# A change to a kernel

A Trainium2 kernel in raw Bass. Each change is traced through the code before it is run; then its result is given, and at the end why.

## The inputs

From the reference program:

~~~python
kernel_name = 'mk_dlrm_tower_d1_rec_r8_60fe41'
~~~

The reference program's inputs, by name, type and shape:

~~~text
dense_ctx: float32 [512, 16]
ids: int32 [512, 32]
tbl_0: float32 [12500, 64]
tbl_1: float32 [12500, 64]
tbl_2: float32 [12500, 64]
tbl_3: float32 [125000, 64]
tbl_4: float32 [1000, 64]
tbl_5: float32 [12500, 64]
tbl_6: float32 [1250, 64]
tbl_7: float32 [1000, 64]
tbl_8: float32 [1250, 64]
tbl_9: float32 [1250, 64]
tbl_10: float32 [12500, 64]
tbl_11: float32 [1000, 64]
tbl_12: float32 [1250, 64]
tbl_13: float32 [125000, 64]
tbl_14: float32 [125000, 64]
tbl_15: float32 [1000, 64]
tbl_16: float32 [1000, 64]
tbl_17: float32 [12500, 64]
tbl_18: float32 [12500, 64]
tbl_19: float32 [1000, 64]
tbl_20: float32 [12500, 64]
tbl_21: float32 [1000, 64]
tbl_22: float32 [1250, 64]
tbl_23: float32 [1000, 64]
tbl_24: float32 [1250, 64]
tbl_25: float32 [1250, 64]
tbl_26: float32 [1250, 64]
tbl_27: float32 [1000, 64]
tbl_28: float32 [1000, 64]
tbl_29: float32 [1250, 64]
tbl_30: float32 [1000, 64]
tbl_31: float32 [1000, 64]
W_top1: float32 [272, 512]
b_top1: float32 [512]
W_top2: float32 [512, 256]
b_top2: float32 [256]
W_top3: float32 [256, 1]
L0_rec_kernel: float32 [64, 496, 64]
L0_rec_W: float32 [256, 496]
L0_rec_b: float32 [256]
~~~

## The kernel

This version passes the check below.

~~~python
from contextlib import ExitStack
import concourse.bass as bass
from concourse import mybir
FIELDS, DIM = 32, 64
PAIRS = FIELDS * (FIELDS - 1) // 2
PAIR_SPLIT = 4
PBLOCK = PAIRS // PAIR_SPLIT
BATCH, ROWS = 512, 128
TILES = BATCH // ROWS
STEPS = TILES // 2
D1, CTX, H1, H2 = 256, 16, 512, 256
GROUP = 4
GROUPS = FIELDS // GROUP
MIXED_FROM = 4
SPLIT_FIELDS = [j for j in range(FIELDS) if j // GROUP >= MIXED_FROM and j % GROUP >= GROUP // 2]
WHOLE_FIELDS = [j for j in range(1, FIELDS) if j not in SPLIT_FIELDS]
MIXED_GROUPS = GROUPS - MIXED_FROM
ACT_SHARE = 0.42
POOL_UNITS = ()
GATHERS = 4
GATHER_AT = (0, 1, 2, 3, 4, 5, 6, 7)
POOL_LEVELS = (32, 16, 8)
POOL_LAG = 5
KCHUNK = 16 * DIM
ROWS_LAG = 1
RAW_BUFFERS = 3
def first_column(j):
    return sum(k for k in WHOLE_FIELDS if k < j and k % 2 == j % 2) * DIM
def first_split_column(j):
    return sum(k for k in SPLIT_FIELDS if k < j) * DIM
KCOLS = max(first_column(j) + j * DIM for j in WHOLE_FIELDS)
KCHUNKS = -(-KCOLS // KCHUNK)
SPLIT_COLS = first_split_column(FIELDS)
def cut_units():
    order = []
    for group in range(GROUPS):
        kinds = [], []
        for j in range(max(1, group * GROUP), (group + 1) * GROUP):
            parts = 1 if j <= 16 else 2 if j < FIELDS - 2 else 3
            edges = [j * c // parts for c in range(parts + 1)]
            kinds[j in SPLIT_FIELDS].extend((j, a, b - a) for a, b in zip(edges, edges[1:]))
        for c in range(max(map(len, kinds))):
            order += [kind[c] for kind in kinds if c < len(kind)]
    return order
UNITS_OF = cut_units()
UNITS = len(UNITS_OF)
SEED = 2 * UNITS
T_BUFFERS = 3
PRODUCT_BUFFERS = 6
assert UNITS % T_BUFFERS == 0 and UNITS % PRODUCT_BUFFERS == 0
TAIL_STAGES = 5
TAIL_AFTER = (14, 20, 26, 32, 38)
def act_pairs(u):
    return 0 if u in POOL_UNITS else max(1, round(UNITS_OF[u][2] * ACT_SHARE))
def sums_behind(u):
    own = [u - 1] if u > 1 and u - 1 not in POOL_UNITS else []
    pooled = [u - POOL_LAG] if u - POOL_LAG in POOL_UNITS else []
    return own + pooled + ([u] if u == UNITS - 1 else [])
DVE_ORDER = [v for u in range(UNITS) for v in sums_behind(u)]
ACT_ORDER = [u for u in range(UNITS) if u not in POOL_UNITS]
assert sorted(DVE_ORDER) == list(range(1, UNITS)) and POOL_LAG < PRODUCT_BUFFERS
def summed(order, u):
    if u < 0:
        return summed(order, u + UNITS) - len(order)
    while u >= 0 and u not in order:
        u -= 1
    return order.index(u) + 1 if u >= 0 else 0
def begins_group(u):
    group = UNITS_OF[u][0] // GROUP
    return group if u == 0 or UNITS_OF[u - 1][0] // GROUP != group else None
def units_through(group):
    if group < 0:
        return units_through(group + GROUPS) - UNITS
    return sum(j // GROUP <= group for j, *_ in UNITS_OF)
SPLIT_AT = {4 + 3 * c: j for c, j in enumerate(SPLIT_FIELDS)}
LOAD_RAW_AT = 2
def build(nc, tables, ids, k_cols, k_twice, w_pairs, b_pairs, ctx_t, w1, b1, w2, b2, w3, y):
    f32, f32r, i32 = mybir.dt.float32, mybir.dt.float32r, mybir.dt.int32
    ALU, ACT, AX = mybir.AluOpType, mybir.ActivationFunctionType, mybir.AxisListType
    ctx = ExitStack()
    with ctx:
        def sb(name, shape, dt=f32):
            return ctx.enter_context(nc.sbuf_tensor(name, shape, dt))
        def sem(name):
            return ctx.enter_context(nc.semaphore(name))
        k_sb = sb("k_sb", [128, KCOLS])
        ids_sb = sb("ids_sb", [ROWS, TILES + 1, FIELDS], i32)
        rows_id = [sb(f"rows_id{h}", [ROWS, FIELDS], i32) for h in range(2)]
        emb = [sb(f"emb{h}", [ROWS, FIELDS * DIM]) for h in range(2)]
        emb_t = [[sb(f"emb_t{s}{p}", [128, GROUP // 2 * ROWS]) for p in range(2)] for s in range(2)]
        emb_parts = [[sb(f"emb_parts{s}{p}", [128, 2, ROWS], f32r) for p in range(2)] for s in range(2)]
        k_raw = [sb(f"k_raw{r}", [128, (FIELDS - 1) * DIM]) for r in range(RAW_BUFFERS)]
        k_split = sb("k_split", [128, SPLIT_COLS], f32r)
        product = [sb(f"product{g}", [ROWS, 16, DIM]) for g in range(PRODUCT_BUFFERS)]
        pij = [sb(f"pij{h}", [ROWS, PAIRS]) for h in range(2)]
        pij_t = sb("pij_t", [PBLOCK, PAIR_SPLIT, ROWS])
        z_t = sb("z_t", [128, D1 // 128, ROWS])
        h1_t = sb("h1_t", [128, H1 // 128, ROWS])
        h2_t = sb("h2_t", [128, H2 // 128, ROWS])
        y_row = sb("y_row", [1, ROWS + BATCH])
        ident = sb("ident", [128, 128])
        w_pairs_sb = sb("w_pairs_sb", [PBLOCK, PAIR_SPLIT, D1])
        b_pairs_sb = sb("b_pairs_sb", [128, D1 // 128])
        ctx_sb = sb("ctx_sb", [CTX, ROWS + BATCH])
        w1z_sb = sb("w1z_sb", [128, D1 // 128, H1])
        w1c_sb = sb("w1c_sb", [CTX, H1])
        b1_sb = sb("b1_sb", [128, H1 // 128])
        w2_sb = sb("w2_sb", [128, H1 // 128, H2])
        b2_sb = sb("b2_sb", [128, H2 // 128])
        w3_sb = sb("w3_sb", [128, H2 // 128])
        t_ps = [ctx.enter_context(nc.psum_tensor(f"t_ps{p}", [ROWS, 16, DIM], f32))
                for p in range(T_BUFFERS)]
        emb_ps = ctx.enter_context(nc.psum_tensor("emb_ps", [128, 512], f32))
        tail_ps = ctx.enter_context(nc.psum_tensor("tail_ps", [128, 512], f32))
        ids_loaded = sem("ids_loaded")
        ids_copied = sem("ids_copied")
        gathered = [[sem(f"gathered{h}_{g}") for g in range(GROUPS)] for h in range(2)]
        k_loaded = [sem(f"k_loaded{c}") for c in range(KCHUNKS)]
        raw_loaded = [sem(f"raw_loaded{r}") for r in range(RAW_BUFFERS)]
        k_hi_ready = sem("k_hi_ready")
        k_split_ready = sem("k_split_ready")
        pool_added = sem("pool_added")
        weights_loaded = sem("weights_loaded")
        zeroed = sem("zeroed")
        ident_ready = sem("ident_ready")
        emb_in_psum = sem("emb_in_psum")
        emb_copied = sem("emb_copied")
        emb_split = sem("emb_split")
        rows_doubled = [sem(f"rows_doubled{s}") for s in range(2)]
        t_ready = sem("t_ready")
        product_ready = sem("product_ready")
        act_summed = sem("act_summed")
        dve_summed = sem("dve_summed")
        tail_mm = sem("tail_mm")
        tail_out = sem("tail_out")
        y_stored = sem("y_stored")
        gathers_begun = sem("gathers_begun")
        WEIGHTS = [(w_pairs_sb[:, :, :], w_pairs), (b_pairs_sb[:, :], b_pairs),
                   (w1z_sb[:, :, :], w1[0:D1, :].rearrange("(c p) o -> p c o", p=128)),
                   (ctx_sb[:, :], ctx_t), (w1c_sb[:, :], w1[D1:D1 + CTX, :]), (b1_sb[:, :], b1),
                   (w2_sb[:, :, :], w2.rearrange("(c p) o -> p c o", p=128)),
                   (b2_sb[:, :], b2), (w3_sb[:, :], w3)]
        block = ctx.enter_context(nc.Block())
        @block.sync
        def _(sp):
            sp.dma_start(ids_sb[:, 0:TILES, :], ids.rearrange("(t b) f -> b t f", b=ROWS)).then_inc(ids_loaded, 16)
            for c in range(KCHUNKS):
                if c >= 1:
                    sp.wait_ge(gathered[0][min(c - 1, GROUPS - 2)], 16 * GROUP)
                cols = slice(c * KCHUNK, min((c + 1) * KCHUNK, KCOLS))
                sp.dma_start(k_sb[:, cols], k_cols[:, cols]).then_inc(k_loaded[c], 16)
            sp.wait_ge(gathered[0][GROUPS - 2], 16 * GROUP)
            for to, of in WEIGHTS:
                sp.dma_start(to, of).then_inc(weights_loaded, 16)
            with sp.Fori(0, STEPS) as step:
                for h in range(2):
                    for c in range(MIXED_GROUPS):
                        slot = (MIXED_FROM + c) % 2
                        sp.wait_ge(emb_split, SEED + (step * 2 + h) * MIXED_GROUPS + c + 1)
                        for p in range(2):
                            own, other = slice(p * DIM, (p + 1) * DIM), slice((1 - p) * DIM, (2 - p) * DIM)
                            parts = emb_parts[slot][p]
                            sp.dma_start(parts[other, :, :].bitcast(f32), parts[own, :, :].bitcast(f32))\
                              .then_inc(rows_doubled[slot], 16)
            sp.wait_ge(tail_out, SEED + (TILES + 1) * TAIL_STAGES)
            sp.dma_start(y, y_row[:, ROWS:ROWS + BATCH]).then_inc(y_stored, 16)
            sp.wait_ge(y_stored, 16)
        @block.gpsimd
        def _(pool):
            pool.memset(ident[:, :], 0.0).then_inc(ident_ready, 1)
            pool.wait_ge(ident_ready, 1)
            pool.affine_select(out=ident[:, :], in_=ident[:, :], compare_op=ALU.not_equal, fill=1.0,
                               base=0, pattern=[[-1, 128]], channel_multiplier=1).then_inc(ident_ready, 1)
            pool.wait_ge(ids_loaded, 16)
            def begin_gathers(step, h):
                pool.wait_ge(product_ready, SEED + (step * 2 + h - 1) * UNITS)
                pool.tensor_copy(rows_id[h][:, :], ids_sb[:, bass.ds(step * 2 + h, 1), :]
                                 if not isinstance(step, int) else ids_sb[:, step * 2 + h, :])\
                    .then_inc(ids_copied, 1)
                pool.wait_ge(ids_copied, step * 2 + h + 1)
                pool.sem_inc(gathers_begun, 1)
            def gather(h, fields):
                for f in fields:
                    pool.indirect_dma_start(
                        emb[h][:, f * DIM:(f + 1) * DIM], None, tables[f],
                        bass.IndirectOffsetOnAxis(rows_id[h][:, f:f + 1], 0),
                    ).then_inc(gathered[h][f // GROUP], 16)
            def add_products(step, h, u):
                tile, n = step * 2 + h, UNITS_OF[u][2]
                pool.wait_ge(product_ready, SEED + tile * UNITS + u + 1)
                for c, left in enumerate(POOL_LEVELS):
                    begun = (tile * len(POOL_UNITS) + POOL_UNITS.index(u)) * len(POOL_LEVELS) + c
                    terms = product[u % PRODUCT_BUFFERS]
                    if c > 0:
                        pool.wait_ge(pool_added, begun)
                    pool.tensor_tensor(terms[:, 0:n, 0:left], terms[:, 0:n, 0:left],
                                       terms[:, 0:n, left:2 * left], ALU.add).then_inc(pool_added, 1)
            begin_gathers(0, 0)
            gather(0, range(FIELDS))
            with pool.Fori(0, STEPS) as step:
                for h in range(2):
                    if h == 0:
                        begin_gathers(step, 1)
                    else:
                        with pool.If(step < STEPS - 1):
                            begin_gathers(step + 1, 0)
                    for u in range(UNITS):
                        if u in GATHER_AT:
                            c = GATHER_AT.index(u) * GATHERS
                            if h == 0:
                                gather(1, range(c, c + GATHERS))
                            else:
                                with pool.If(step < STEPS - 1):
                                    gather(0, range(c, c + GATHERS))
                        if u in POOL_UNITS:
                            add_products(step, h, u)
        @block.tensor
        def _(pe):
            pe.wait_ge(ident_ready, 2)
            pe.wait_ge(zeroed, 5)
            def transpose_rows(step, h, group):
                pe.wait_ge(emb_copied, SEED + (step * 2 + h) * GROUPS + group)
                splits = max(0, group - MIXED_FROM)
                pe.wait_ge(emb_split, SEED + (step * 2 + h) * MIXED_GROUPS + splits)
                pe.wait_ge(gathered[h][group], (step + 1) * 16 * GROUP)
                for m in range(GROUP // 2):
                    at = (group * GROUP + 2 * m) * DIM
                    done = pe.transpose(emb_ps[:, m * ROWS:(m + 1) * ROWS], emb[h][:, at:at + 2 * DIM], ident[:, :])
                done.then_inc(emb_in_psum, 1)
            def tail(tile, before, stage):
                pe.wait_ge(tail_out, SEED + tile * TAIL_STAGES + stage)
                if stage == 0:
                    pe.wait_ge(dve_summed, SEED + tile * len(DVE_ORDER))
                    pe.wait_ge(act_summed, SEED + tile * len(ACT_ORDER))
                    for c in range(PAIR_SPLIT):
                        done = pe.transpose(tail_ps[0:PBLOCK, c * ROWS:(c + 1) * ROWS],
                                            pij[before][:, c * PBLOCK:(c + 1) * PBLOCK], ident[:, :])
                if stage == 1:
                    pe.wait_ge(weights_loaded, 16 * len(WEIGHTS))
                    for o in range(D1 // 128):
                        for c in range(PAIR_SPLIT):
                            done = pe.matmul(tail_ps[:, o * ROWS:(o + 1) * ROWS],
                                             w_pairs_sb[:, c, o * 128:(o + 1) * 128], pij_t[:, c, :],
                                             start=c == 0, stop=c == PAIR_SPLIT - 1)
                if stage == 2:
                    for o in range(H1 // 128):
                        for c in range(D1 // 128):
                            pe.matmul(tail_ps[:, o * ROWS:(o + 1) * ROWS],
                                      w1z_sb[:, c, o * 128:(o + 1) * 128], z_t[:, c, :],
                                      start=c == 0, stop=False)
                        done = pe.matmul(tail_ps[:, o * ROWS:(o + 1) * ROWS],
                                         w1c_sb[:, o * 128:(o + 1) * 128],
                                         ctx_sb[:, bass.ds(tile * ROWS, ROWS)],
                                         start=False, stop=True)
                if stage == 3:
                    for o in range(H2 // 128):
                        for c in range(H1 // 128):
                            done = pe.matmul(tail_ps[:, o * ROWS:(o + 1) * ROWS],
                                             w2_sb[:, c, o * 128:(o + 1) * 128], h1_t[:, c, :],
                                             start=c == 0, stop=c == H1 // 128 - 1)
                if stage == 4:
                    for c in range(H2 // 128):
                        done = pe.matmul(tail_ps[0:1, 0:ROWS], w3_sb[:, c:c + 1], h2_t[:, c, :],
                                         start=c == 0, stop=c == H2 // 128 - 1)
                done.then_inc(tail_mm, 1)
            transpose_rows(0, 0, 0)
            with pe.Fori(0, STEPS) as step:
                for h in range(2):
                    for u, (j, i0, n) in enumerate(UNITS_OF):
                        group = begins_group(u)
                        if group is not None:
                            if group + 1 < GROUPS:
                                transpose_rows(step, h, group + 1)
                            elif h == 0:
                                transpose_rows(step, 1, 0)
                            else:
                                with pe.If(step < STEPS - 1):
                                    transpose_rows(step + 1, 0, 0)
                            pe.wait_ge(emb_copied, SEED + (step * 2 + h) * GROUPS + group + 1)
                            if group >= MIXED_FROM:
                                before = (group - MIXED_FROM) // 2
                                pe.wait_ge(rows_doubled[group % 2],
                                           ((step * 2 + h) * MIXED_GROUPS // 2 + before + 1) * 32)
                        pe.wait_ge(product_ready, SEED + (step * 2 + h) * UNITS + u + 1 - T_BUFFERS)
                        banks = [(a, min(8, n - a)) for a in range(0, n, 8)]
                        place = j % GROUP // 2
                        if j in WHOLE_FIELDS:
                            at = first_column(j) + i0 * DIM
                            for c in range(at // KCHUNK, (at + n * DIM - 1) // KCHUNK + 1):
                                pe.wait_ge(k_loaded[c], 16)
                            for a, w in banks:
                                done = pe.matmul(t_ps[u % T_BUFFERS][:, a:a + w, :],
                                                 emb_t[j // GROUP % 2][j % 2][:, place * ROWS:(place + 1) * ROWS],
                                                 k_sb[:, at + a * DIM:at + (a + w) * DIM],
                                                 start=True, stop=True)
                        else:
                            at = first_split_column(j) + i0 * DIM
                            pe.wait_ge(k_split_ready, SPLIT_FIELDS.index(j) + 1)
                            for part in range(2):
                                for a, w in banks:
                                    done = pe.matmul(t_ps[u % T_BUFFERS][:, a:a + w, :],
                                                     emb_parts[j // GROUP % 2][j % 2][:, part, :],
                                                     k_split[:, at + a * DIM:at + (a + w) * DIM],
                                                     start=part == 0, stop=part == 1)
                        done.then_inc(t_ready, 1)
                        if u in TAIL_AFTER:
                            tail(step * 2 + h, 1 - h, TAIL_AFTER.index(u))
            for stage in range(TAIL_STAGES):
                tail(TILES, 1, stage)
        @block.vector
        def _(dve):
            for s in range(2):
                for p in range(2):
                    dve.memset(emb_t[s][p][(1 - p) * DIM:(2 - p) * DIM, :], 0.0).then_inc(zeroed, 1)
            dve.memset(pij[1][:, :], 0.0).then_inc(zeroed, 1)
            def sum_products(step, h, u):
                j, i0, n = UNITS_OF[u]
                tile, n = step * 2 + h, n - act_pairs(u)
                terms = product[u % PRODUCT_BUFFERS][:, 0:n, :]
                if u in POOL_UNITS:
                    done = (tile * len(POOL_UNITS) + POOL_UNITS.index(u) + 1) * len(POOL_LEVELS)
                    dve.wait_ge(pool_added, done)
                    terms = product[u % PRODUCT_BUFFERS][:, 0:n, 0:POOL_LEVELS[-1]]
                dve.wait_ge(product_ready, SEED + tile * UNITS + u + 1)
                q = j * (j - 1) // 2 + i0
                dve.tensor_reduce(pij[h][:, q:q + n], terms, AX.X, ALU.add).then_inc(dve_summed, 1)
            def split_kernel(j):
                c, at = SPLIT_FIELDS.index(j), first_split_column(j)
                dve.wait_ge(k_hi_ready, c + 1)
                low = k_split[DIM:2 * DIM, at:at + j * DIM]
                dve.tensor_tensor(low, k_raw[c % RAW_BUFFERS][DIM:2 * DIM, 0:j * DIM],
                                  low.bitcast(f32), ALU.subtract).then_inc(k_split_ready, 1)
            def split_rows(step, h, group):
                dve.wait_ge(emb_copied, SEED + (step * 2 + h) * GROUPS + group + 1)
                for p in range(2):
                    parts, own = emb_parts[group % 2][p], slice(p * DIM, (p + 1) * DIM)
                    done = dve.tensor_tensor(parts[own, 1, :], emb_ps[own, ROWS:2 * ROWS],
                                             parts[own, 0, :].bitcast(f32), ALU.subtract)
                done.then_inc(emb_split, 1)
            with dve.Fori(0, STEPS) as step:
                for h in range(2):
                    dve.wait_ge(tail_mm, SEED + (step * 2 + h - 1) * TAIL_STAGES + 1)
                    for u, (j, i0, n) in enumerate(UNITS_OF):
                        tile, before = step * 2 + h, u - PRODUCT_BUFFERS
                        dve.wait_ge(t_ready, SEED + tile * UNITS + u + 1)
                        dve.wait_ge(act_summed, SEED + tile * len(ACT_ORDER) + summed(ACT_ORDER, before))
                        dve.wait_ge(dve_summed, SEED + tile * len(DVE_ORDER) + summed(DVE_ORDER, before))
                        dve.tensor_tensor(
                            product[u % PRODUCT_BUFFERS][:, 0:n, :], t_ps[u % T_BUFFERS][:, 0:n, :],
                            emb[h][:, i0 * DIM:(i0 + n) * DIM].rearrange("p (i e) -> p i e", e=DIM),
                            ALU.mult).then_inc(product_ready, 1)
                        group = begins_group(u - ROWS_LAG) if u >= ROWS_LAG else None
                        if group is not None and MIXED_FROM <= group + 1 < GROUPS:
                            split_rows(step, h, group + 1)
                        for v in sums_behind(u):
                            sum_products(step, h, v)
                        if h == 0 and u in SPLIT_AT:
                            with dve.If(step < 1):
                                split_kernel(SPLIT_AT[u])
        @block.scalar
        def _(act):
            for s in (product_ready, act_summed, dve_summed, t_ready, emb_copied, emb_split, tail_mm, tail_out):
                act.nop().then_inc(s, SEED)
            def copy_rows(step, h, group):
                tile = step * 2 + h
                act.wait_ge(emb_in_psum, tile * GROUPS + group + 1)
                act.wait_ge(t_ready, SEED + tile * UNITS + units_through(group - 2))
                for p in range(2):
                    own = slice(p * DIM, (p + 1) * DIM)
                    wholes = ROWS if group >= MIXED_FROM else 2 * ROWS
                    done = act.copy(emb_t[group % 2][p][own, 0:wholes], emb_ps[own, 0:wholes])
                    if group >= MIXED_FROM:
                        done = act.copy(emb_parts[group % 2][p][own, 0, :], emb_ps[own, ROWS:2 * ROWS])
                done.then_inc(emb_copied, 1)
            def load_raw(c):
                at, cols = first_split_column(SPLIT_FIELDS[c]), SPLIT_FIELDS[c] * DIM
                act.dma_start(k_raw[c % RAW_BUFFERS][:, 0:cols], k_twice[:, at:at + cols])\
                   .then_inc(raw_loaded[c % RAW_BUFFERS], 16)
            def split_kernel(j):
                c, at = SPLIT_FIELDS.index(j), first_split_column(j)
                act.wait_ge(raw_loaded[c % RAW_BUFFERS], 16 * (c // RAW_BUFFERS + 1))
                act.copy(k_split[:, at:at + j * DIM], k_raw[c % RAW_BUFFERS][:, 0:j * DIM]).then_inc(k_hi_ready, 1)
                if 1 <= c <= len(SPLIT_FIELDS) - RAW_BUFFERS:
                    act.wait_ge(k_split_ready, c)
                    load_raw(c + RAW_BUFFERS - 1)
            def sum_products(step, h, u):
                j, i0, n = UNITS_OF[u]
                act.wait_ge(product_ready, SEED + (step * 2 + h) * UNITS + u + 1)
                q = j * (j - 1) // 2 + i0
                for i in range(n - act_pairs(u), n):
                    terms = product[u % PRODUCT_BUFFERS][:, i, :]
                    done = act.activation(terms, terms, ACT.Copy, accum_out=pij[h][:, q + i:q + i + 1])
                done.then_inc(act_summed, 1)
            def tail(tile, stage):
                act.wait_ge(tail_mm, SEED + tile * TAIL_STAGES + stage + 1)
                if stage == 0:
                    done = act.copy(pij_t[:, :, :].rearrange("q c b -> q (c b)"), tail_ps[0:PBLOCK, :])
                if stage == 1:
                    act.wait_ge(weights_loaded, 16 * len(WEIGHTS))
                    for o in range(D1 // 128):
                        done = act.activation(z_t[:, o, :], tail_ps[:, o * ROWS:(o + 1) * ROWS],
                                              ACT.Identity, bias=b_pairs_sb[:, o:o + 1])
                if stage == 2:
                    for o in range(H1 // 128):
                        done = act.activation(h1_t[:, o, :], tail_ps[:, o * ROWS:(o + 1) * ROWS],
                                              ACT.Relu, bias=b1_sb[:, o:o + 1])
                if stage == 3:
                    for o in range(H2 // 128):
                        done = act.activation(h2_t[:, o, :], tail_ps[:, o * ROWS:(o + 1) * ROWS],
                                              ACT.Relu, bias=b2_sb[:, o:o + 1])
                if stage == 4:
                    done = act.copy(y_row[:, bass.ds(tile * ROWS, ROWS)] if not isinstance(tile, int) else
                                    y_row[:, tile * ROWS:(tile + 1) * ROWS], tail_ps[0:1, 0:ROWS])
                done.then_inc(tail_out, 1)
            copy_rows(0, 0, 0)
            with act.Fori(0, STEPS) as step:
                for h in range(2):
                    for u, (j, i0, n) in enumerate(UNITS_OF):
                        group = begins_group(u)
                        if h == 0 and u == LOAD_RAW_AT:
                            with act.If(step < 1):
                                for c in range(RAW_BUFFERS):
                                    load_raw(c)
                        if h == 0 and u in SPLIT_AT:
                            with act.If(step < 1):
                                split_kernel(SPLIT_AT[u])
                        if group is not None:
                            if group + 1 < GROUPS:
                                copy_rows(step, h, group + 1)
                            elif h == 0:
                                copy_rows(step, 1, 0)
                            else:
                                with act.If(step < STEPS - 1):
                                    copy_rows(step + 1, 0, 0)
                        if u not in POOL_UNITS:
                            sum_products(step, h, u)
                        if u in TAIL_AFTER:
                            tail(step * 2 + h, TAIL_AFTER.index(u))
            for stage in range(TAIL_STAGES):
                tail(TILES, stage)
def kernel(dense_ctx, ids, W_top1, b_top1, W_top2, b_top2, W_top3, L0_rec_kernel, L0_rec_W, L0_rec_b,
           **tbl):
    import numpy as np
    import concourse.bacc as bacc
    from concourse.bass_utils import run_bass_kernel_spmd
    def columns(v):
        return np.ascontiguousarray(np.asarray(v).reshape(-1, 128).T)
    i, j = np.triu_indices(FIELDS, k=1)
    number = {(int(a), int(b)): p for p, (a, b) in enumerate(zip(i, j))}
    order = [number[a, b] for b in range(FIELDS) for a in range(b)]
    kern = np.asarray(L0_rec_kernel)[:, order, :].reshape(DIM, PAIRS * DIM)
    k_cols = np.zeros((128, KCOLS), kern.dtype)
    for f in WHOLE_FIELDS:
        at, q, half = first_column(f), f * (f - 1) // 2 * DIM, f % 2 * DIM
        k_cols[half:half + DIM, at:at + f * DIM] = kern[:, q:q + f * DIM]
    split = [kern[:, f * (f - 1) // 2 * DIM:f * (f + 1) // 2 * DIM] for f in SPLIT_FIELDS]
    k_twice = np.concatenate([np.concatenate(split, axis=1)] * 2)
    w_pairs = np.asarray(L0_rec_W)[:, order].T.reshape(PAIR_SPLIT, PBLOCK, D1).transpose(1, 0, 2)
    ctx_t = np.zeros((CTX, ROWS + BATCH), np.asarray(dense_ctx).dtype)
    ctx_t[:, ROWS:] = np.asarray(dense_ctx).T
    arrays = {f"tbl_{f}": np.asarray(tbl[f"tbl_{f}"]) for f in range(FIELDS)}
    arrays |= {
        "ids": np.asarray(ids), "k_cols": k_cols, "k_twice": k_twice, "w_pairs": np.ascontiguousarray(w_pairs),
        "b_pairs": columns(L0_rec_b), "ctx_t": ctx_t,
        "w1": np.asarray(W_top1), "b1": columns(b_top1), "w2": np.asarray(W_top2),
        "b2": columns(b_top2), "w3": columns(W_top3),
    }
    nc = bacc.Bacc("TRN2", target_bir_lowering=False, num_devices=1)
    given = {name: nc.dram_tensor(name, a.shape, mybir.dt.from_np(a.dtype), kind="ExternalInput").ap()
             for name, a in arrays.items()}
    y = nc.dram_tensor("y", (1, BATCH), mybir.dt.float32, kind="ExternalOutput").ap()
    tables = [given.pop(f"tbl_{f}") for f in range(FIELDS)]
    build(nc, tables, *given.values(), y)
    got = run_bass_kernel_spmd(nc, [arrays], core_ids=[0])
    return got.results[0]["y"].reshape(BATCH, 1)
~~~

## The check

Each version is built for the chip and then run in the instruction-level simulator with its race detector on. The run must end, and the outputs must be finite and agree with the reference within bounds. A version can fail by a data race, a semaphore race, a deadlock, NaN or inf, wrong values, a read of memory that it has not written, or a refusal by the build. The simulator fills memory that was never written with NaN and refuses most reads of bytes that still belong to an earlier tile.

## Change 1, to the kernel above

~~~diff
--- before.py
+++ after.py
@@ -15,14 +15,13 @@
 SPLIT_FIELDS = [j for j in range(FIELDS) if j // GROUP >= MIXED_FROM and j % GROUP >= GROUP // 2]
 WHOLE_FIELDS = [j for j in range(1, FIELDS) if j not in SPLIT_FIELDS]
 MIXED_GROUPS = GROUPS - MIXED_FROM
-ACT_SHARE = 0.42
+ACT_SHARE = 0.45
 POOL_UNITS = ()
 GATHERS = 4
 GATHER_AT = (0, 1, 2, 3, 4, 5, 6, 7)
 POOL_LEVELS = (32, 16, 8)
 POOL_LAG = 5
 KCHUNK = 16 * DIM
-ROWS_LAG = 1
 RAW_BUFFERS = 3
 def first_column(j):
     return sum(k for k in WHOLE_FIELDS if k < j and k % 2 == j % 2) * DIM
@@ -51,7 +50,11 @@
 TAIL_STAGES = 5
 TAIL_AFTER = (14, 20, 26, 32, 38)
 def act_pairs(u):
-    return 0 if u in POOL_UNITS else max(1, round(UNITS_OF[u][2] * ACT_SHARE))
+    if u in POOL_UNITS:
+        return 0
+    pairs = [0 if v in POOL_UNITS else UNITS_OF[v][2] for v in range(u + 1)]
+    share = round(sum(pairs) * ACT_SHARE) - round(sum(pairs[:u]) * ACT_SHARE)
+    return max(1, share)
 def sums_behind(u):
     own = [u - 1] if u > 1 and u - 1 not in POOL_UNITS else []
     pooled = [u - POOL_LAG] if u - POOL_LAG in POOL_UNITS else []
@@ -65,9 +68,30 @@
     while u >= 0 and u not in order:
         u -= 1
     return order.index(u) + 1 if u >= 0 else 0
+ROWS_AT = {2: 3, 6: 4, 14: 5, 21: 6, 29: 7, 37: 0, 41: 1, 45: 2}
+FIRST_ROWS_AT = {0: 1, 3: 2, 7: 3, 10: 4, 14: 5, 21: 6, 29: 7, 37: 0, 41: 1, 45: 2}
+NEXT_TILE_FROM = 37
+ROWS_LAG = 4
+ROW_SLOTS = 4
 def begins_group(u):
     group = UNITS_OF[u][0] // GROUP
     return group if u == 0 or UNITS_OF[u - 1][0] // GROUP != group else None
+def rows_at(eng, step, h, u, do, lag=0):
+    group, first = ROWS_AT.get(u - lag), FIRST_ROWS_AT.get(u - lag)
+    if h == 0 and group != first:
+        if first is not None:
+            with eng.If(step < 1):
+                do(step, h, first)
+        if group is not None:
+            with eng.If(step > 0):
+                do(step, h, group)
+    elif group is not None and u - lag < NEXT_TILE_FROM:
+        do(step, h, group)
+    elif group is not None and h == 0:
+        do(step, 1, group)
+    elif group is not None:
+        with eng.If(step < STEPS - 1):
+            do(step + 1, 0, group)
 def units_through(group):
     if group < 0:
         return units_through(group + GROUPS) - UNITS
@@ -87,7 +111,7 @@
         ids_sb = sb("ids_sb", [ROWS, TILES + 1, FIELDS], i32)
         rows_id = [sb(f"rows_id{h}", [ROWS, FIELDS], i32) for h in range(2)]
         emb = [sb(f"emb{h}", [ROWS, FIELDS * DIM]) for h in range(2)]
-        emb_t = [[sb(f"emb_t{s}{p}", [128, GROUP // 2 * ROWS]) for p in range(2)] for s in range(2)]
+        emb_t = [[sb(f"emb_t{s}{p}", [128, GROUP // 2 * ROWS]) for p in range(2)] for s in range(ROW_SLOTS)]
         emb_parts = [[sb(f"emb_parts{s}{p}", [128, 2, ROWS], f32r) for p in range(2)] for s in range(2)]
         k_raw = [sb(f"k_raw{r}", [128, (FIELDS - 1) * DIM]) for r in range(RAW_BUFFERS)]
         k_split = sb("k_split", [128, SPLIT_COLS], f32r)
@@ -217,7 +241,7 @@
         @block.tensor
         def _(pe):
             pe.wait_ge(ident_ready, 2)
-            pe.wait_ge(zeroed, 5)
+            pe.wait_ge(zeroed, 2 * ROW_SLOTS + 1)
             def transpose_rows(step, h, group):
                 pe.wait_ge(emb_copied, SEED + (step * 2 + h) * GROUPS + group)
                 splits = max(0, group - MIXED_FROM)
@@ -267,15 +291,9 @@
             with pe.Fori(0, STEPS) as step:
                 for h in range(2):
                     for u, (j, i0, n) in enumerate(UNITS_OF):
+                        rows_at(pe, step, h, u, transpose_rows)
                         group = begins_group(u)
                         if group is not None:
-                            if group + 1 < GROUPS:
-                                transpose_rows(step, h, group + 1)
-                            elif h == 0:
-                                transpose_rows(step, 1, 0)
-                            else:
-                                with pe.If(step < STEPS - 1):
-                                    transpose_rows(step + 1, 0, 0)
                             pe.wait_ge(emb_copied, SEED + (step * 2 + h) * GROUPS + group + 1)
                             if group >= MIXED_FROM:
                                 before = (group - MIXED_FROM) // 2
@@ -290,7 +308,7 @@
                                 pe.wait_ge(k_loaded[c], 16)
                             for a, w in banks:
                                 done = pe.matmul(t_ps[u % T_BUFFERS][:, a:a + w, :],
-                                                 emb_t[j // GROUP % 2][j % 2][:, place * ROWS:(place + 1) * ROWS],
+                                                 emb_t[j // GROUP % ROW_SLOTS][j % 2][:, place * ROWS:(place + 1) * ROWS],
                                                  k_sb[:, at + a * DIM:at + (a + w) * DIM],
                                                  start=True, stop=True)
                         else:
@@ -309,7 +327,7 @@
                 tail(TILES, 1, stage)
         @block.vector
         def _(dve):
-            for s in range(2):
+            for s in range(ROW_SLOTS):
                 for p in range(2):
                     dve.memset(emb_t[s][p][(1 - p) * DIM:(2 - p) * DIM, :], 0.0).then_inc(zeroed, 1)
             dve.memset(pij[1][:, :], 0.0).then_inc(zeroed, 1)
@@ -331,6 +349,8 @@
                 dve.tensor_tensor(low, k_raw[c % RAW_BUFFERS][DIM:2 * DIM, 0:j * DIM],
                                   low.bitcast(f32), ALU.subtract).then_inc(k_split_ready, 1)
             def split_rows(step, h, group):
+                if group < MIXED_FROM:
+                    return
                 dve.wait_ge(emb_copied, SEED + (step * 2 + h) * GROUPS + group + 1)
                 for p in range(2):
                     parts, own = emb_parts[group % 2][p], slice(p * DIM, (p + 1) * DIM)
@@ -349,9 +369,8 @@
                             product[u % PRODUCT_BUFFERS][:, 0:n, :], t_ps[u % T_BUFFERS][:, 0:n, :],
                             emb[h][:, i0 * DIM:(i0 + n) * DIM].rearrange("p (i e) -> p i e", e=DIM),
                             ALU.mult).then_inc(product_ready, 1)
-                        group = begins_group(u - ROWS_LAG) if u >= ROWS_LAG else None
-                        if group is not None and MIXED_FROM <= group + 1 < GROUPS:
-                            split_rows(step, h, group + 1)
+                        if ROWS_AT.get(u - ROWS_LAG, 0) >= MIXED_FROM or FIRST_ROWS_AT.get(u - ROWS_LAG, 0) >= MIXED_FROM:
+                            rows_at(dve, step, h, u, split_rows, ROWS_LAG)
                         for v in sums_behind(u):
                             sum_products(step, h, v)
                         if h == 0 and u in SPLIT_AT:
@@ -364,11 +383,14 @@
             def copy_rows(step, h, group):
                 tile = step * 2 + h
                 act.wait_ge(emb_in_psum, tile * GROUPS + group + 1)
-                act.wait_ge(t_ready, SEED + tile * UNITS + units_through(group - 2))
+                held = group - ROW_SLOTS
+                if group >= MIXED_FROM:
+                    held = max(held, group - 2 if group - 2 >= MIXED_FROM else group + 2 - GROUPS)
+                act.wait_ge(t_ready, SEED + tile * UNITS + units_through(held))
                 for p in range(2):
                     own = slice(p * DIM, (p + 1) * DIM)
                     wholes = ROWS if group >= MIXED_FROM else 2 * ROWS
-                    done = act.copy(emb_t[group % 2][p][own, 0:wholes], emb_ps[own, 0:wholes])
+                    done = act.copy(emb_t[group % ROW_SLOTS][p][own, 0:wholes], emb_ps[own, 0:wholes])
                     if group >= MIXED_FROM:
                         done = act.copy(emb_parts[group % 2][p][own, 0, :], emb_ps[own, ROWS:2 * ROWS])
                 done.then_inc(emb_copied, 1)
@@ -416,7 +438,6 @@
             with act.Fori(0, STEPS) as step:
                 for h in range(2):
                     for u, (j, i0, n) in enumerate(UNITS_OF):
-                        group = begins_group(u)
                         if h == 0 and u == LOAD_RAW_AT:
                             with act.If(step < 1):
                                 for c in range(RAW_BUFFERS):
@@ -424,14 +445,7 @@
                         if h == 0 and u in SPLIT_AT:
                             with act.If(step < 1):
                                 split_kernel(SPLIT_AT[u])
-                        if group is not None:
-                            if group + 1 < GROUPS:
-                                copy_rows(step, h, group + 1)
-                            elif h == 0:
-                                copy_rows(step, 1, 0)
-                            else:
-                                with act.If(step < STEPS - 1):
-                                    copy_rows(step + 1, 0, 0)
+                        rows_at(act, step, h, u, copy_rows)
                         if u not in POOL_UNITS:
                             sum_products(step, h, u)
                         if u in TAIL_AFTER:
~~~

### Trace

1. The diff, hunk by hunk.
- Constants: `ACT_SHARE` 0.42 to 0.45; `ROWS_LAG` leaves the head of the file and returns later as 4.
- `act_pairs`: a cumulative share, which splits each unit's `product` between the two summing engines.
- New `ROWS_AT`, `FIRST_ROWS_AT`, `NEXT_TILE_FROM`, `ROW_SLOTS = 4` and `rows_at`, the schedule for the row transposes.
- `emb_t`: 2 slots become 4, with four more memsets and the `zeroed` wait at 9.
- PE: `rows_at(pe, ...)` replaces the transposes at group starts; the matmul slot is `j // GROUP % ROW_SLOTS`.
- Vector: `split_rows` returns early below group 4 and is called through `rows_at` with lag 4.
- Scalar: `copy_rows` has a new `held`; `rows_at(act, ...)` replaces the group-start copies.

2. Unit numbers. Group 0 has fields 1, 2, 3, one unit each (0-2); groups 1, 2, 3 have four units each (3-6, 7-10, 11-14). Group 4 has 1+2+2+2 = 7 (15-21), group 5 has 8 (22-29), group 6 has 8 (30-37), group 7 has 2+2+3+3 = 10 (38-47). `UNITS` = 48, divisible by 3 and 6, so the asserts hold, and `SEED` = 96.

3. Space. The four added `emb_t` tensors hold 256 fp32 each, 4 KiB per partition. `KCOLS` is 9984 columns (39936 B), `k_split` 50176 B, `k_raw` 23808 B, `product` 24576 B, `emb` 16384 B, `emb_t` 8192 B; with the rest the sum is about 198200 B. The Trainium skill gives about 208 KiB usable (212992 B) on its SBUF page, so it fits.

4. Can `act_pairs` leave the vector engine zero pairs? Unit 0: max(1, 0) = 1 of n = 1, and `sums_behind` skips unit 0. Unit 1: round(1.35) - round(0.45) = 1 of 2. Unit 2: round(2.7) - 1 = 2 of 3. Later units have n of 4 or more with a share near 0.45n, so both sides keep at least one.

5. Are the new slots zeroed? Vector writes `emb_t[s][p][(1 - p) * DIM:(2 - p) * DIM, :]` for s = 0..3, eight increments, plus one for `pij[1]`: 9, and `pe.wait_ge(zeroed, 2 * ROW_SLOTS + 1)` asks for 9. `copy_rows` writes only the `own` half, so zeros survive.

6. Is a slot overwritten while it is read?
- Group 4: `held = max(0, -2)` = 0, `units_through(0)` = 3, so slot 0's group 0 is finished.
- Group 6: `max(2, 4)` = 4, so 22 units, which covers `emb_parts[0]` of group 4.
- Group 0 of the next tile: `held` = -4, 22 - 48 = -26, so the current tile's unit 21 is finished, the last reader of slot 0.
- Groups 1 and 2 of the next tile: -18 and -10, covering groups 5 and 6.
- Group 3 at u = 2: `held` = -1 gives 0, the whole former tile.
`act.wait_ge(t_ready, SEED + tile * UNITS + units_through(held))` closes all of these.

7. Does each tile transpose every group once, in order? Tile 0: group 0 before the loop, then `FIRST_ROWS_AT` 1 at 0, 2 at 3, 3 at 7, 4 at 10, 5 at 14, 6 at 21, 7 at 29. At u = 2 and 6 in tile 0, `group != first` puts the call under `eng.If(step > 0)`, so it does nothing. Groups 0, 1, 2 of tile 1 come at 37, 41, 45; tile 1 then takes 3 at 2, 4 at 6, and so on. The order is right for PE and scalar alike.

8. The wait inside the transpose. For group 5, `splits = max(0, group - MIXED_FROM)` = 1, and `pe.wait_ge(emb_split, SEED + (step * 2 + h) * MIXED_GROUPS + splits)` in tile 0 asks for 97: group 4's split must have ended, since it reads `emb_ps`. When does vector perform that split?

9. Vector in tile 0. At u = 10, u - 4 = 6: `group` = 4, `first` = None, so the call is under `If(step > 0)` and skipped at step 0. At u = 14, u - 4 = 10: `group` = None, `first` = 4, so `If(step < 1)` runs `split_rows(0, 0, 4)`. In the loop body that comes after `dve.wait_ge(t_ready, SEED + tile * UNITS + u + 1)`, which at u = 14 asks for 96 + 15 = 111, and after unit 14's product. No earlier line increments `emb_split` beyond the seed of 96.

10. PE in tile 0. At u = 14, `rows_at(pe, step, h, u, transpose_rows)` stands first in the loop body. `ROWS_AT[14]` and `FIRST_ROWS_AT[14]` are both 5, so control goes to `elif group is not None and u - lag < NEXT_TILE_FROM: do(step, h, group)`. PE waits for `emb_split` >= 97 before issuing unit 14's matmul. PE has done units 0-13, so `t_ready` stands at 96 + 14 = 110.

11. Could anything else move? PE waits at 96 for 97; vector waits at 110 for 111, and only PE's unit 14 (`done.then_inc(t_ready, 1)`) adds it. Scalar can finish group 4's copy at u = 10, then at u = 14 waits for `emb_in_psum` of group 5, which PE never reaches. SP waits on `emb_split` 97 and Pool cannot add to either count. The cycle is closed, independent of timing. Both engines take their instructions in order, so a later split cannot overtake the wait.

12. Do the later tiles have this cycle? In tile 1 group 4 is split at u = 10, before PE's transpose of group 5 at u = 14; group 5 at 18 against 21, group 6 at 25 against 29, group 7 at 33 against 37. Those orders are fine. Only the first tile's start, 10 against 14, equals the lag exactly.

13. Could another fault precede it? Up to unit 13, transposes of groups 1-4 wait for `emb_copied` of the former group, gathers and zeroing are waited for, and each group's first matmul waits for its own `emb_copied`. No unordered access or unwritten read shows there.

14. Weighing: the slot, space and share changes close. The first-tile cycle between PE at u = 14 (`emb_split` 97) and vector at u = 14 (`t_ready` 111) is certain on every schedule, so the forecast is that the run stops there in deadlock.

Verdict before the run: it deadlocks (chance of passing: 3 in 100).

### Result

The version deadlocked.

~~~text
DeadlockException: Deadlock detected!
simulate(): machine quiescent with 5 timeline(s) still parked — deadlock:
  Core 0: PE waits for DVE, DVE waits for PE.
  The program has branches, so an instruction said to be still to come may never run.
  Core 0: PE is stuck at I-4064 (FusedRegOps, just before kernel.py:252): emb_split (Sem139) is 96 and must be >= 97. DVE I-1908 (TensorTensor, kernel.py:357) adds 1 on each pass of its loop, and DVE is stuck in that loop at I-1958; 8 more instructions would add to it.
  Core 0: DVE is stuck at I-1958 (EventSemaphore, just before kernel.py:368): t_ready (Sem142) is 110 and must be >= 111. PE I-577 (Matmult, kernel.py:310) adds 1 on each pass of its loop, and PE is stuck in that loop at I-4064; 95 more instructions would add to it.
  Core 0: ACT is stuck at I-3115 (EventSemaphore, just before kernel.py:393): emb_in_psum (Sem137) is 5 and must be >= 6. PE I-561 (Matmult, kernel.py:252) adds 1 on each pass of its loop, and PE is stuck in that loop at I-4064; 19 more instructions would add to it.
  Core 0: PL is stuck at I-4047 (FusedRegOps, just before kernel.py:201): product_ready (Sem143) is 110 and must be >= 144. DVE I-1783 (TensorTensor, kernel.py:368) adds 1 on each pass of its loop, and DVE is stuck in that loop at I-1958; 95 more instructions would add to it.
  Core 0: SP is stuck at I-94 (DMACopy, kernel.py:187): emb_split (Sem139) is 96 and must be >= 97. DVE I-1908 (TensorTensor, kernel.py:357) adds 1 on each pass of its loop, and DVE is stuck in that loop at I-1958; 8 more instructions would add to it.
~~~

## Trying a fix

Steps 8 to 11 found it: PE at I-4064 needs `emb_split` 97 before transposing group 5, while DVE at I-1958 needs `t_ready` 111 before splitting group 4. `FIRST_ROWS_AT` gives that pair 10 and 14, exactly `ROWS_LAG`. A repair must bring the first tile's split before unit 14.

~~~diff
--- before.py
+++ after.py
@@ -70,5 +70,5 @@
     return order.index(u) + 1 if u >= 0 else 0
 ROWS_AT = {2: 3, 6: 4, 14: 5, 21: 6, 29: 7, 37: 0, 41: 1, 45: 2}
-FIRST_ROWS_AT = {0: 1, 3: 2, 7: 3, 10: 4, 14: 5, 21: 6, 29: 7, 37: 0, 41: 1, 45: 2}
+FIRST_ROWS_AT = {0: 1, 3: 2, 7: 3, 9: 4, 14: 5, 21: 6, 29: 7, 37: 0, 41: 1, 45: 2}
 NEXT_TILE_FROM = 37
 ROWS_LAG = 4
~~~

Vector now splits group 4 at u = 13, needing only `t_ready` 110, which PE supplies before its transpose at u = 14. Group 4's transpose at u = 9 needs group 3's copy from u = 7; its scalar copy needs only three finished units. Later splits fall at 18, 25 and 33, before 21, 29 and 37. Space and counts stay equal. The remaining risk is a race or wrong value past unit 14, hidden by the deadlock. Chance of passing: 90 in 100.

The patched version passed the check.

The run confirms that the pass reaches its end with group 4's first-tile split at u = 13, one unit before the transpose at 14; the patched version was not run on a chip. The patch cures the fault by moving the transpose and copy of group 4, with the split, one unit earlier, and leaves `ROWS_LAG`, the slots and the share as the change set them. No other table entry has this fault: 18, 25 and 33 precede 21, 29 and 37. The sentence that a repair must bring the split before unit 14 was too strict: the split has to come at an earlier unit than group 5's transpose, so moving that transpose, with its copy, to unit 15 in the first tile's table would also open this cycle (not run).

## Why change 1 failed

The deciding rule is that vector's split, at its transpose's unit plus `ROWS_LAG`, has to fall at a smaller unit than the next group's transpose on PE. PE transposes at the head of a unit, before that unit's matmul, and vector splits after waiting for it. The rule comes from the code and is confirmed by the message.

In the passing kernel group 4 was split at u = 12 and group 5 transposed at u = 15. A chip would hang too (not run): the waits form a cycle, and the Trainium skill's page on hangs names unsatisfiable semaphore waits as a cause.

The trace in hindsight. The trace's forecast was right, and steps 8 to 11 decided it. Scalar was parked where step 11 put it.

Step 6 has one slip: unit 21 is a piece of field 19, a split field, and reads `emb_parts`. Slot 0 of `emb_t` is last read by unit 19 (field 17), which the same wait covers, so its closing stands. Recounted: 48 units, `SEED` 96, `zeroed` 9, about 198200 B, and the pairs 10/14, 18/21, 25/29, 33/37 of step 12.

The pass of the patched version agrees with steps 3 to 6 on slots, space and share, since those lines are unchanged in it; of step 7 only the entry for group 4 differs, 9 in place of 10. The run showed no second fault, as step 13 found for the units before the stop.

To carry over. When a hand-written schedule table feeds several engines with a lag, list, for the first trip's table as well as the steady one, the unit where each engine signals and the unit where the other waits. Where the signal stands behind that unit's own work, and the waiting engine issues that work only after its wait, the signal has to come at an earlier unit, not the same one. Where it does not, as with PE's transpose and scalar's copy of one group, the same unit is fine.
